# A change to a kernel

A Trainium2 kernel in raw Bass. Each change is traced through the code before it is run; then its result is given, and at the end why.

## The inputs

From the reference program:

~~~python
kernel_name = 'mk_dlrm_tower_d1_rec_r8_2623c5'
~~~

The reference program's inputs, by name, type and shape:

~~~text
dense_ctx: float32 [512, 16]
ids: int32 [512, 40]
tbl_0: float32 [125000, 64]
tbl_1: float32 [12500, 64]
tbl_2: float32 [1000, 64]
tbl_3: float32 [1000, 64]
tbl_4: float32 [1000, 64]
tbl_5: float32 [125000, 64]
tbl_6: float32 [1250, 64]
tbl_7: float32 [12500, 64]
tbl_8: float32 [1250, 64]
tbl_9: float32 [12500, 64]
tbl_10: float32 [12500, 64]
tbl_11: float32 [125000, 64]
tbl_12: float32 [1000, 64]
tbl_13: float32 [12500, 64]
tbl_14: float32 [1250, 64]
tbl_15: float32 [12500, 64]
tbl_16: float32 [1250, 64]
tbl_17: float32 [1000, 64]
tbl_18: float32 [1250, 64]
tbl_19: float32 [1250, 64]
tbl_20: float32 [1250, 64]
tbl_21: float32 [1250, 64]
tbl_22: float32 [1250, 64]
tbl_23: float32 [1250, 64]
tbl_24: float32 [1000, 64]
tbl_25: float32 [1250, 64]
tbl_26: float32 [12500, 64]
tbl_27: float32 [1000, 64]
tbl_28: float32 [1000, 64]
tbl_29: float32 [1000, 64]
tbl_30: float32 [1250, 64]
tbl_31: float32 [1250, 64]
tbl_32: float32 [1000, 64]
tbl_33: float32 [1000, 64]
tbl_34: float32 [1000, 64]
tbl_35: float32 [1000, 64]
tbl_36: float32 [1000, 64]
tbl_37: float32 [1000, 64]
tbl_38: float32 [1250, 64]
tbl_39: float32 [1250, 64]
W_top1: float32 [796, 512]
b_top1: float32 [512]
W_top2: float32 [512, 256]
b_top2: float32 [256]
W_top3: float32 [256, 1]
L0_rec_W: float32 [780, 64, 64]
~~~

## The kernel

This version passes the check below.

~~~python
from contextlib import ExitStack
import concourse.bass as bass
from concourse import mybir
F32 = mybir.dt.float32
I32 = mybir.dt.int32
ALU = mybir.AluOpType
ACT = mybir.ActivationFunctionType
ROWS = 128
BANK = 512
FIELDS = 40
DIM = 64
BATCH = 512
DENSE = 16
CHUNKS = BATCH // ROWS
UNITS = FIELDS // 2
QUAD = 32
ROUND = 4
DUO_SLOTS = 3
PROD_SLOTS = 8
GATHER_SLOTS = 4
W_SLOTS = 10
RAMP = 10
SUBROUNDS = QUAD // 2
DENSE_AT = 104
def pair_index(i, j):
    return i * FIELDS - i * (i + 1) // 2 + (j - i - 1)
HOT_FIELDS = [2, 3, 4, 12]
HOT_UNITS = len(HOT_FIELDS) // 2
LANES = 125
HOT_SLOTS = 3
FIELD_ORDER = HOT_FIELDS + [f for f in range(FIELDS) if f not in HOT_FIELDS]
def fields_of(u):
    return FIELD_ORDER[2 * u], FIELD_ORDER[2 * u + 1]
class Plan:
    def __init__(self):
        self.duos = []
        self.first = [0] * UNITS
        for u in range(UNITS):
            self.first[u] = len(self.duos)
            self.duos += [(k, u, False) for k in range(u)]
            if u % 2:
                self.duos.append((u - 1, u, True))
        self.rounds = len(self.duos) // ROUND
        assert self.rounds * ROUND == len(self.duos)
        self.subrounds = len(self.duos) // 2
        self.blocks = -(-self.subrounds // SUBROUNDS)
        self.tail_rows = 2 * (self.subrounds - SUBROUNDS * (self.blocks - 1))
    def tile_pairs(self, d, half):
        k, l, own = self.duos[d]
        if own:
            a, b = fields_of(l if half else k)
            return ((b, a), None) if half else (None, (a, b))
        i = fields_of(k)[half]
        return tuple((i, j) for j in fields_of(l))
    def last_unit(self, d):
        return self.duos[d][1]
    def place(self, d, half):
        s = d // 2
        return s // SUBROUNDS, 2 * (d % 2) + half, 2 * (s % SUBROUNDS)
    def transposed_at(self, u):
        if u < RAMP:
            return self.first[u]
        return (self.first[u] // ROUND - 1) * ROUND
def dlrm_tower(nc, ids, hot_ids, lane_rows, tables, w1_in, w2_in, head_in, dense_in, w_in, identity, selector, out):
    plan = Plan()
    NBLK = plan.blocks
    H1 = w1_in.shape[2]
    H2 = w2_in.shape[2]
    M1, M2 = H1 // ROWS, H2 // ROWS
    TAIL_K = DENSE_AT + DENSE
    with ExitStack() as ctx:
        def sb(name, shape, dt=F32):
            return ctx.enter_context(nc.sbuf_tensor(name, shape, dt))
        def psum(name, shape):
            return ctx.enter_context(nc.psum_tensor(name, shape, F32))
        def sem(name):
            return ctx.enter_context(nc.semaphore(name))
        ids_sb = sb("ids_sb", [ROWS, CHUNKS, FIELDS], I32)
        ident = sb("ident", [ROWS, ROWS])
        select = sb("select", [ROWS, 2 * QUAD])
        per_lane = lane_rows.shape[1]
        hot_ids_sb = sb("hot_ids_sb", [LANES, HOT_UNITS, 2, BATCH], I32)
        lane_rows_sb = sb("lane_rows_sb", [LANES, per_lane])
        hot_tables = sb("hot_tables", [LANES, HOT_UNITS, 2, per_lane * DIM])
        hot = sb("hot", [LANES, HOT_SLOTS, 2, BATCH])
        gathered = sb("gathered", [ROWS, GATHER_SLOTS, CHUNKS, 2 * DIM])
        x = sb("x", [ROWS, UNITS, BATCH])
        w = sb("w", [ROWS, W_SLOTS, ROUND, ROWS])
        prod = sb("prod", [ROWS, PROD_SLOTS, 2, BATCH])
        zT = sb("zT", [ROWS, NBLK, BATCH])
        w1 = sb("w1", [ROWS, NBLK, H1])
        w2 = sb("w2", [ROWS, M1, H2])
        head = sb("head", [ROWS, M1 + 2 * M2])
        h1 = sb("h1", [ROWS, M1, BATCH])
        h2 = sb("h2", [ROWS, M2, BATCH])
        y_row = sb("y_row", [1, BATCH])
        b1, b2, w3 = head[:, 0:M1], head[:, M1:M1 + M2], head[:, M1 + M2:M1 + 2 * M2]
        y_ps = psum("y_ps", [ROWS, DUO_SLOTS, 2, BANK])
        z_ps = psum("z_ps", [ROWS, BANK])
        t_ps = psum("t_ps", [ROWS, BANK])
        h1_ps = [t_ps[:, :], y_ps[:, 0, 0, :], y_ps[:, 0, 1, :], y_ps[:, 1, 0, :]]
        h2_ps = [y_ps[:, 1, 1, :], y_ps[:, 2, 0, :]]
        out_ps = y_ps[0:1, 2, 1, :]
        assert M1 == len(h1_ps) and M2 == len(h2_ps)
        ids_loaded = sem("ids_loaded")
        ident_loaded = sem("ident_loaded")
        select_loaded = sem("select_loaded")
        head_loaded = sem("head_loaded")
        w1_loaded = sem("w1_loaded")
        dense_loaded = sem("dense_loaded")
        lane_rows_loaded = sem("lane_rows_loaded")
        hot_ids_loaded = [sem(f"hot_ids_loaded{u}") for u in range(HOT_UNITS)]
        hot_tables_loaded = [sem(f"hot_tables_loaded{u}") for u in range(HOT_UNITS)]
        hot_ready = sem("hot_ready")
        hot_used = sem("hot_used")
        w_loaded = [sem(f"w_loaded{s}") for s in range(W_SLOTS)]
        unit_gathered = [sem(f"unit_gathered{s}") for s in range(GATHER_SLOTS)]
        unit_transposed = sem("unit_transposed")
        x_ready = sem("x_ready")
        y_ready = sem("y_ready")
        prod_ready = sem("prod_ready")
        summed = sem("summed")
        z_saved = sem("z_saved")
        tail_saved = sem("tail_saved")
        h1_summed = sem("h1_summed")
        h1_ready = sem("h1_ready")
        h2_summed = sem("h2_summed")
        h2_ready = sem("h2_ready")
        out_summed = sem("out_summed")
        out_ready = sem("out_ready")
        out_stored = sem("out_stored")
        block = ctx.enter_context(nc.Block())
        @block.sync
        def _(sp):
            sp.dma_start(ids_sb[:, :, :], ids).then_inc(ids_loaded, 16)
            for u in range(HOT_UNITS):
                sp.dma_start(hot_ids_sb[:, u, :, :],
                             hot_ids[u:u + 1, :, :].broadcast_to([LANES, 2, BATCH])).then_inc(hot_ids_loaded[u], 16)
            sp.dma_start(ident[:, :], identity).then_inc(ident_loaded, 16)
            for r in range(plan.rounds):
                slot = r % W_SLOTS
                if r == 2:
                    sp.wait_ge(x_ready, 1)
                if r >= W_SLOTS:
                    sp.wait_ge(y_ready, ROUND * (r - W_SLOTS + 1))
                sp.dma_start(w[:, slot, :, :], w_in[:, ROUND * r:ROUND * (r + 1), :]).then_inc(w_loaded[slot], 16)
            sp.wait_ge(out_ready, 1)
            sp.dma_start(out.rearrange("b o -> o b"), y_row[:, :]).then_inc(out_stored, 16)
            sp.wait_ge(out_stored, 16)
        @block.gpsimd
        def _(pool):
            pool.wait_ge(ids_loaded, 16)
            for u in range(HOT_UNITS, UNITS):
                slot = u % GATHER_SLOTS
                if u >= HOT_UNITS + GATHER_SLOTS:
                    pool.wait_ge(unit_transposed, u - HOT_UNITS - GATHER_SLOTS + 1)
                for s, f in enumerate(fields_of(u)):
                    for c in range(CHUNKS):
                        nc.gpsimd.indirect_dma_start(
                            gathered[:, slot, c, s * DIM:(s + 1) * DIM], None, tables[f][:, :],
                            bass.IndirectOffsetOnAxis(ap=ids_sb[:, c, f:f + 1], axis=0),
                        ).then_inc(unit_gathered[slot], 16)
        @block.scalar
        def _(act):
            act.dma_start(lane_rows_sb[:, :], lane_rows).then_inc(lane_rows_loaded, 16)
            for u in range(HOT_UNITS):
                for s, f in enumerate(fields_of(u)):
                    act.dma_start(hot_tables[:, u, s, :],
                                  tables[f].rearrange("(p q) e -> p (q e)", q=per_lane)).then_inc(
                                      hot_tables_loaded[u], 16)
            act.dma_start(select[:, :], selector).then_inc(select_loaded, 16)
            act.dma_start(head[:, :], head_in).then_inc(head_loaded, 16)
            act.dma_start(zT[DENSE_AT:TAIL_K, NBLK - 1, :], dense_in).then_inc(dense_loaded, 16)
            def save_x(u):
                if u < HOT_UNITS:
                    act.wait_ge(hot_used, per_lane * (u + 1))
                else:
                    act.wait_ge(unit_transposed, u - HOT_UNITS + 1)
                nc.scalar.copy(x[:, u, :], t_ps[:, :]).then_inc(x_ready, 1)
            def save_z(b):
                act.wait_ge(summed, SUBROUNDS * (b + 1))
                nc.scalar.copy(zT[:, b, :], z_ps[:, :]).then_inc(z_saved, 1)
            saved = 0
            for d in range(len(plan.duos)):
                for u in range(UNITS):
                    if plan.transposed_at(u) == d:
                        save_x(u)
                if d == ROUND * 12:
                    act.dma_start(w1[:, :, :], w1_in).then_inc(w1_loaded, 16)
                    act.dma_start(w2[:, :, :], w2_in).then_inc(w1_loaded, 16)
                if d % ROUND == 0 and saved < NBLK - 1 and 2 * SUBROUNDS * (saved + 1) <= d - ROUND:
                    save_z(saved)
                    saved += 1
            while saved < NBLK - 1:
                save_z(saved)
                saved += 1
            act.wait_ge(summed, plan.subrounds)
            nc.scalar.copy(zT[0:3 * QUAD, NBLK - 1, :], z_ps[0:3 * QUAD, :]).then_inc(z_saved, 1)
            act.wait_ge(head_loaded, 16)
            for m in range(M1):
                act.wait_ge(h1_summed, m + 1)
                nc.scalar.activation(h1[:, m, :], h1_ps[m], ACT.Relu, bias=b1[:, m:m + 1]).then_inc(h1_ready, 1)
            for m in range(M2):
                act.wait_ge(h2_summed, m + 1)
                nc.scalar.activation(h2[:, m, :], h2_ps[m], ACT.Relu, bias=b2[:, m:m + 1]).then_inc(h2_ready, 1)
            act.wait_ge(out_summed, 1)
            nc.scalar.copy(y_row[:, :], out_ps).then_inc(out_ready, 1)
        @block.vector
        def _(dve):
            dve.wait_ge(lane_rows_loaded, 16)
            for u in range(HOT_UNITS):
                dve.wait_ge(hot_ids_loaded[u], 16)
                for q in range(per_lane):
                    n = per_lane * u + q
                    if n >= HOT_SLOTS:
                        dve.wait_ge(hot_used, n - HOT_SLOTS + 1)
                    nc.vector.tensor_scalar(hot[:, n % HOT_SLOTS, :, :], hot_ids_sb[:, u, :, :],
                                            lane_rows_sb[:, q:q + 1], None, ALU.is_equal).then_inc(hot_ready, 1)
            for d, (k, l, own) in enumerate(plan.duos):
                if d == plan.first[l]:
                    dve.wait_ge(x_ready, l + 1)
                dve.wait_ge(y_ready, d + 1)
                if d >= PROD_SLOTS:
                    dve.wait_ge(summed, (d - PROD_SLOTS) // 2 + 1)
                if own:
                    factor = x[:, k:k + 2, :]
                else:
                    factor = x[:, l:l + 1, :].broadcast_to([ROWS, 2, BATCH])
                nc.vector.tensor_tensor(prod[:, d % PROD_SLOTS, :, :], y_ps[:, d % DUO_SLOTS, :, :], factor,
                                        ALU.mult).then_inc(prod_ready, 1)
            dve.wait_ge(summed, plan.subrounds)
            nc.vector.tensor_copy(zT[3 * QUAD:3 * QUAD + plan.tail_rows, NBLK - 1, :],
                                  z_ps[3 * QUAD:3 * QUAD + plan.tail_rows, :]).then_inc(tail_saved, 1)
        @block.tensor
        def _(pe):
            def pick_unit(u):
                pe.wait_ge(hot_tables_loaded[u], 32)
                if u:
                    pe.wait_ge(x_ready, u)
                for q in range(per_lane):
                    n = per_lane * u + q
                    pe.wait_ge(hot_ready, n + 1)
                    for s in range(2):
                        last = nc.tensor.matmul(t_ps[s * DIM:(s + 1) * DIM, :],
                                                hot_tables[:, u, s, q * DIM:(q + 1) * DIM],
                                                hot[:, n % HOT_SLOTS, s, :], start=q == 0, stop=q == per_lane - 1)
                    last.then_inc(hot_used, 1)
            def transpose_unit(u):
                turn = (u - HOT_UNITS) // GATHER_SLOTS + 1
                pe.wait_ge(unit_gathered[u % GATHER_SLOTS], 16 * 2 * CHUNKS * turn)
                pe.wait_ge(x_ready, u)
                for c in range(CHUNKS):
                    last = nc.tensor.transpose(t_ps[:, c * ROWS:(c + 1) * ROWS],
                                               gathered[:, u % GATHER_SLOTS, c, :], ident[:, :])
                last.then_inc(unit_transposed, 1)
            have = {"x": 0}
            def interact(d):
                k, l, own = plan.duos[d]
                r = d // ROUND
                if d % ROUND == 0:
                    pe.wait_ge(w_loaded[r % W_SLOTS], 16 * (r // W_SLOTS + 1))
                need = (l if own else k) + 1
                if need > have["x"]:
                    pe.wait_ge(x_ready, need)
                    have["x"] = need
                if d >= DUO_SLOTS:
                    pe.wait_ge(prod_ready, d - DUO_SLOTS + 1)
                for half in range(2):
                    rows = slice(half * DIM, half * DIM + DIM)
                    u = k + half if own else k
                    last = nc.tensor.matmul(y_ps[:, d % DUO_SLOTS, half, :], w[rows, r % W_SLOTS, d % ROUND, :],
                                            x[rows, u, :], start=True, stop=True)
                last.then_inc(y_ready, 1)
            def sum_duos(s):
                b, _, row = plan.place(2 * s, 0)
                if row == 0 and b:
                    pe.wait_ge(z_saved, b)
                closes = row == 2 * SUBROUNDS - 2 or s == plan.subrounds - 1
                for d in (2 * s, 2 * s + 1):
                    pe.wait_ge(prod_ready, d + 1)
                for d in (2 * s, 2 * s + 1):
                    for half in range(2):
                        q = plan.place(d, half)[1]
                        last = nc.tensor.matmul(z_ps[q * QUAD:(q + 1) * QUAD, :],
                                                select[:, QUAD - 1 - row:2 * QUAD - 1 - row],
                                                prod[:, d % PROD_SLOTS, half, :], start=row == 0, stop=closes)
                last.then_inc(summed, 1)
            def sum_round(r):
                for s in range(ROUND // 2 * r, ROUND // 2 * (r + 1)):
                    sum_duos(s)
            def layer1(m, blocks):
                for b in blocks:
                    rows = slice(0, TAIL_K if b == NBLK - 1 else ROWS)
                    last = nc.tensor.matmul(h1_ps[m], w1[rows, b, m * ROWS:(m + 1) * ROWS], zT[rows, b, :],
                                            start=(b == 0), stop=(b == NBLK - 1))
                return last
            pe.wait_ge(ident_loaded, 16)
            for d in range(len(plan.duos)):
                for u in range(UNITS):
                    if plan.transposed_at(u) == d:
                        if u < HOT_UNITS:
                            pick_unit(u)
                        else:
                            transpose_unit(u)
                interact(d)
                if d == ROUND - 1:
                    pe.wait_ge(select_loaded, 16)
                if d % ROUND == ROUND - 1 and d >= ROUND:
                    sum_round(d // ROUND - 1)
            pe.wait_ge(w1_loaded, 32)
            pe.wait_ge(z_saved, NBLK - 1)
            layer1(0, range(NBLK - 1))
            sum_round(plan.rounds - 1)
            for m in range(1, M1):
                layer1(m, range(NBLK - 1))
            pe.wait_ge(dense_loaded, 16)
            pe.wait_ge(z_saved, NBLK)
            pe.wait_ge(tail_saved, 1)
            for m in range(M1):
                layer1(m, [NBLK - 1]).then_inc(h1_summed, 1)
            for m in range(M2):
                for k in range(M1):
                    if m == 0:
                        pe.wait_ge(h1_ready, k + 1)
                    last = nc.tensor.matmul(h2_ps[m], w2[:, k, m * ROWS:(m + 1) * ROWS], h1[:, k, :],
                                            start=(k == 0), stop=(k == M1 - 1))
                last.then_inc(h2_summed, 1)
            pe.wait_ge(head_loaded, 16)
            for k in range(M2):
                pe.wait_ge(h2_ready, k + 1)
                last = nc.tensor.matmul(out_ps, w3[:, k:k + 1], h2[:, k, :], start=(k == 0), stop=(k == M2 - 1))
            last.then_inc(out_summed, 1)
def kernel(**inputs):
    import numpy as np
    import concourse.bacc as bacc
    from concourse.bass_utils import run_bass_kernel_spmd
    plan = Plan()
    identity = np.eye(ROWS, dtype=np.float32)
    selector = np.zeros((ROWS, 2 * QUAD), np.float32)
    selector[:DIM, QUAD - 1] = 1.0
    selector[DIM:, QUAD] = 1.0
    W = np.asarray(inputs["L0_rec_W"])
    w_rows = np.zeros((ROWS, len(plan.duos), ROWS), np.float32)
    W_top1 = np.asarray(inputs["W_top1"])
    w1_rows = np.zeros((ROWS, plan.blocks, W_top1.shape[1]), np.float32)
    for d in range(len(plan.duos)):
        for half in range(2):
            b, q, row = plan.place(d, half)
            for side, pair in enumerate(plan.tile_pairs(d, half)):
                if pair is None:
                    continue
                i, j = pair
                p = pair_index(min(i, j), max(i, j))
                w_rows[half * DIM:(half + 1) * DIM, d, side * DIM:(side + 1) * DIM] = W[p] if i < j else W[p].T
                w1_rows[q * QUAD + row + side, b] = W_top1[p]
    pairs = FIELDS * (FIELDS - 1) // 2
    w1_rows[DENSE_AT:DENSE_AT + DENSE, plan.blocks - 1] = W_top1[pairs:]
    def by_rows(a):
        a = np.asarray(a)
        return a.reshape(-1, ROWS, a.shape[-1] if a.ndim > 1 else 1).transpose(1, 0, 2)
    w2_rows = by_rows(inputs["W_top2"])
    head = np.concatenate([by_rows(inputs[n])[:, :, 0] for n in ("b_top1", "b_top2", "W_top3")], axis=1)
    nc = bacc.Bacc("TRN2", target_bir_lowering=False, num_devices=1)
    arrays = {}
    def given(name, array):
        array = np.ascontiguousarray(array)
        arrays[name] = array
        return nc.dram_tensor(name, array.shape, mybir.dt.from_np(array.dtype), kind="ExternalInput").ap()
    hot_rows = inputs[f"tbl_{HOT_FIELDS[0]}"].shape[0]
    lane_rows = np.arange(hot_rows, dtype=np.float32).reshape(LANES, -1)
    hot_ids = np.asarray(inputs["ids"])[:, HOT_FIELDS].T.reshape(HOT_UNITS, 2, BATCH)
    tables = [given(f"in_tbl_{f}", inputs[f"tbl_{f}"]) for f in range(FIELDS)]
    ids = given("ids_rows", np.asarray(inputs["ids"]).reshape(CHUNKS, ROWS, FIELDS).transpose(1, 0, 2))
    out = nc.dram_tensor("out_0", (BATCH, 1), F32, kind="ExternalOutput").ap()
    dlrm_tower(nc, ids, given("hot_ids", hot_ids), given("lane_rows", lane_rows), tables, given("w1_rows", w1_rows), given("w2_rows", w2_rows), given("head_rows", head),
               given("dense_rows", np.asarray(inputs["dense_ctx"]).T), given("w_rows", w_rows),
               given("identity", identity), given("selector", selector), out)
    r = run_bass_kernel_spmd(nc, [arrays], core_ids=[0])
    return r.results[0]["out_0"]
~~~

## The check

Each version is built for the chip and then run in the instruction-level simulator with its race detector on. The run must end, and the outputs must be finite and agree with the reference within bounds. A version can fail by a data race, a semaphore race, a deadlock, NaN or inf, wrong values, a read of memory that it has not written, or a refusal by the build. The simulator fills memory that was never written with NaN and refuses most reads of bytes that still belong to an earlier tile.

## Change 1, to the kernel above

~~~diff
--- before.py
+++ after.py
@@ -16,12 +16,16 @@
 QUAD = 32
 ROUND = 4
 DUO_SLOTS = 3
-PROD_SLOTS = 8
+PROD_ROUNDS = 4
+PROD_SLOTS = PROD_ROUNDS * ROUND
+LAG = 2
 GATHER_SLOTS = 4
-W_SLOTS = 10
-RAMP = 10
-SUBROUNDS = QUAD // 2
+W_SLOTS = 8
+PAIRED = 12
+QUADS = (UNITS - PAIRED) // 2
+BLOCK_ROUNDS = QUAD // 4
 DENSE_AT = 104
+GATHERS_A_ROUND = 2
 def pair_index(i, j):
     return i * FIELDS - i * (i + 1) // 2 + (j - i - 1)
 HOT_FIELDS = [2, 3, 4, 12]
@@ -33,34 +37,61 @@
     return FIELD_ORDER[2 * u], FIELD_ORDER[2 * u + 1]
 class Plan:
     def __init__(self):
-        self.duos = []
-        self.first = [0] * UNITS
-        for u in range(UNITS):
-            self.first[u] = len(self.duos)
-            self.duos += [(k, u, False) for k in range(u)]
+        pairs = []
+        for u in range(PAIRED):
+            pairs += [("pair", k, u) for k in range(u)]
             if u % 2:
-                self.duos.append((u - 1, u, True))
-        self.rounds = len(self.duos) // ROUND
-        assert self.rounds * ROUND == len(self.duos)
-        self.subrounds = len(self.duos) // 2
-        self.blocks = -(-self.subrounds // SUBROUNDS)
-        self.tail_rows = 2 * (self.subrounds - SUBROUNDS * (self.blocks - 1))
+                pairs.append(("own", u - 1, u))
+        assert len(pairs) % ROUND == 0
+        self.rounds = [pairs[i:i + ROUND] for i in range(0, len(pairs), ROUND)]
+        self.quad_start = []
+        inside = []
+        for c in range(QUADS):
+            u = PAIRED + 2 * c
+            self.quad_start.append(len(self.rounds))
+            inside += [("pair", u, u + 1), ("own", u, u + 1)]
+            if len(inside) == ROUND:
+                self.rounds.append(inside)
+                inside = []
+            for k in range(0, u, 2):
+                self.rounds.append([("low", k, c), ("low", k + 1, c), ("high", k, c), ("high", k + 1, c)])
+        assert not inside
+        self.duos = [d for r in self.rounds for d in r]
+        self.blocks = -(-len(self.rounds) // BLOCK_ROUNDS)
+        self.tail_rows = 4 * (len(self.rounds) - BLOCK_ROUNDS * (self.blocks - 1))
+        left = CHUNKS * 2 * (UNITS - PAIRED)
+        self.added = []
+        for r in range(self.quad_start[0], len(self.rounds)):
+            left -= GATHERS_A_ROUND
+            if self.is_quad(r) and (left <= 0 or r % 2 == 0):
+                self.added.append(r)
+    def is_quad(self, r):
+        return self.rounds[r][0][0] == "low"
+    def first_round(self, u):
+        if u >= PAIRED:
+            return self.quad_start[(u - PAIRED) // 2]
+        return next(d for d, duo in enumerate(self.duos) if u in duo[1:]) // ROUND
+    def transposed_at(self, u):
+        if u >= PAIRED:
+            return ROUND * (self.first_round(u) - 2 + u % 2)
+        return next(d for d, (kind, k, c) in enumerate(self.duos) if c == u)
     def tile_pairs(self, d, half):
-        k, l, own = self.duos[d]
-        if own:
-            a, b = fields_of(l if half else k)
-            return ((b, a), None) if half else (None, (a, b))
+        kind, k, c = self.duos[d]
+        if kind == "own":
+            a, b = fields_of(c if half else k)
+            return ((b, a, slice(0, DIM)), None) if half else (None, (a, b, slice(0, DIM)))
         i = fields_of(k)[half]
-        return tuple((i, j) for j in fields_of(l))
-    def last_unit(self, d):
-        return self.duos[d][1]
+        if kind == "pair":
+            return tuple((i, j, slice(0, DIM)) for j in fields_of(c))
+        part = slice(0, DIM // 2) if kind == "low" else slice(DIM // 2, DIM)
+        u = PAIRED + 2 * c
+        return tuple((i, j, part) for j in fields_of(u) + fields_of(u + 1))
     def place(self, d, half):
-        s = d // 2
-        return s // SUBROUNDS, 2 * (d % 2) + half, 2 * (s % SUBROUNDS)
-    def transposed_at(self, u):
-        if u < RAMP:
-            return self.first[u]
-        return (self.first[u] // ROUND - 1) * ROUND
+        r, n = divmod(d, ROUND)
+        row = 4 * (r % BLOCK_ROUNDS)
+        if not self.is_quad(r):
+            row += 2 * (n // 2)
+        return r // BLOCK_ROUNDS, 2 * (n % 2) + half, row
 def dlrm_tower(nc, ids, hot_ids, lane_rows, tables, w1_in, w2_in, head_in, dense_in, w_in, identity, selector, out):
     plan = Plan()
     NBLK = plan.blocks
@@ -77,7 +108,7 @@
             return ctx.enter_context(nc.semaphore(name))
         ids_sb = sb("ids_sb", [ROWS, CHUNKS, FIELDS], I32)
         ident = sb("ident", [ROWS, ROWS])
-        select = sb("select", [ROWS, 2 * QUAD])
+        select = sb("select", [ROWS, 2, 2 * QUAD])
         per_lane = lane_rows.shape[1]
         hot_ids_sb = sb("hot_ids_sb", [LANES, HOT_UNITS, 2, BATCH], I32)
         lane_rows_sb = sb("lane_rows_sb", [LANES, per_lane])
@@ -85,15 +116,16 @@
         hot = sb("hot", [LANES, HOT_SLOTS, 2, BATCH])
         gathered = sb("gathered", [ROWS, GATHER_SLOTS, CHUNKS, 2 * DIM])
         x = sb("x", [ROWS, UNITS, BATCH])
+        x_quad = sb("x_quad", [ROWS, 2 * QUADS, BATCH])
         w = sb("w", [ROWS, W_SLOTS, ROUND, ROWS])
         prod = sb("prod", [ROWS, PROD_SLOTS, 2, BATCH])
         zT = sb("zT", [ROWS, NBLK, BATCH])
         w1 = sb("w1", [ROWS, NBLK, H1])
         w2 = sb("w2", [ROWS, M1, H2])
         head = sb("head", [ROWS, M1 + 2 * M2])
-        h1 = sb("h1", [ROWS, M1, BATCH])
-        h2 = sb("h2", [ROWS, M2, BATCH])
         y_row = sb("y_row", [1, BATCH])
+        h1 = [prod[:, m // 2, m % 2, :] for m in range(M1)]
+        h2 = [prod[:, M1 // 2 + m // 2, m % 2, :] for m in range(M2)]
         b1, b2, w3 = head[:, 0:M1], head[:, M1:M1 + M2], head[:, M1 + M2:M1 + 2 * M2]
         y_ps = psum("y_ps", [ROWS, DUO_SLOTS, 2, BANK])
         z_ps = psum("z_ps", [ROWS, BANK])
@@ -117,8 +149,10 @@
         unit_gathered = [sem(f"unit_gathered{s}") for s in range(GATHER_SLOTS)]
         unit_transposed = sem("unit_transposed")
         x_ready = sem("x_ready")
+        quad_ready = sem("quad_ready")
         y_ready = sem("y_ready")
         prod_ready = sem("prod_ready")
+        added = sem("added")
         summed = sem("summed")
         z_saved = sem("z_saved")
         tail_saved = sem("tail_saved")
@@ -137,7 +171,7 @@
                 sp.dma_start(hot_ids_sb[:, u, :, :],
                              hot_ids[u:u + 1, :, :].broadcast_to([LANES, 2, BATCH])).then_inc(hot_ids_loaded[u], 16)
             sp.dma_start(ident[:, :], identity).then_inc(ident_loaded, 16)
-            for r in range(plan.rounds):
+            for r in range(len(plan.rounds)):
                 slot = r % W_SLOTS
                 if r == 2:
                     sp.wait_ge(x_ready, 1)
@@ -150,16 +184,34 @@
         @block.gpsimd
         def _(pool):
             pool.wait_ge(ids_loaded, 16)
-            for u in range(HOT_UNITS, UNITS):
+            def gather(g):
+                u, part = divmod(g, 2 * CHUNKS)
+                s, c = divmod(part, CHUNKS)
+                f = fields_of(u)[s]
                 slot = u % GATHER_SLOTS
-                if u >= HOT_UNITS + GATHER_SLOTS:
+                if part == 0 and u >= HOT_UNITS + GATHER_SLOTS:
                     pool.wait_ge(unit_transposed, u - HOT_UNITS - GATHER_SLOTS + 1)
-                for s, f in enumerate(fields_of(u)):
-                    for c in range(CHUNKS):
-                        nc.gpsimd.indirect_dma_start(
-                            gathered[:, slot, c, s * DIM:(s + 1) * DIM], None, tables[f][:, :],
-                            bass.IndirectOffsetOnAxis(ap=ids_sb[:, c, f:f + 1], axis=0),
-                        ).then_inc(unit_gathered[slot], 16)
+                nc.gpsimd.indirect_dma_start(
+                    gathered[:, slot, c, s * DIM:(s + 1) * DIM], None, tables[f][:, :],
+                    bass.IndirectOffsetOnAxis(ap=ids_sb[:, c, f:f + 1], axis=0),
+                ).then_inc(unit_gathered[slot], 16)
+            gathers = 2 * CHUNKS * UNITS
+            g = 2 * CHUNKS * HOT_UNITS
+            while g < 2 * CHUNKS * (PAIRED + 2):
+                gather(g)
+                g += 1
+            for r in range(plan.quad_start[0], len(plan.rounds)):
+                for _ in range(GATHERS_A_ROUND):
+                    if g < gathers:
+                        gather(g)
+                        g += 1
+                if r in plan.added:
+                    for n in range(2):
+                        low = (ROUND * r + n) % PROD_SLOTS
+                        high = low + 2
+                        pool.wait_ge(prod_ready, ROUND * r + n + 3)
+                        nc.gpsimd.tensor_tensor(prod[:, low, :, :], prod[:, low, :, :], prod[:, high, :, :],
+                                                ALU.add).then_inc(added, 1)
         @block.scalar
         def _(act):
             act.dma_start(lane_rows_sb[:, :], lane_rows).then_inc(lane_rows_loaded, 16)
@@ -168,7 +220,7 @@
                     act.dma_start(hot_tables[:, u, s, :],
                                   tables[f].rearrange("(p q) e -> p (q e)", q=per_lane)).then_inc(
                                       hot_tables_loaded[u], 16)
-            act.dma_start(select[:, :], selector).then_inc(select_loaded, 16)
+            act.dma_start(select[:, :, :], selector).then_inc(select_loaded, 16)
             act.dma_start(head[:, :], head_in).then_inc(head_loaded, 16)
             act.dma_start(zT[DENSE_AT:TAIL_K, NBLK - 1, :], dense_in).then_inc(dense_loaded, 16)
             def save_x(u):
@@ -177,32 +229,36 @@
                 else:
                     act.wait_ge(unit_transposed, u - HOT_UNITS + 1)
                 nc.scalar.copy(x[:, u, :], t_ps[:, :]).then_inc(x_ready, 1)
+                if u >= PAIRED:
+                    act.wait_ge(x_ready, u + 1)
+                    for s in range(2):
+                        for h in range(2):
+                            n = 2 * (u % 2) + s
+                            last = nc.scalar.copy(x_quad[n * QUAD:(n + 1) * QUAD, u - PAIRED - u % 2 + h, :],
+                                                  x[s * DIM + h * QUAD:s * DIM + (h + 1) * QUAD, u, :])
+                    last.then_inc(quad_ready, 1)
             def save_z(b):
-                act.wait_ge(summed, SUBROUNDS * (b + 1))
+                act.wait_ge(summed, BLOCK_ROUNDS * (b + 1))
                 nc.scalar.copy(zT[:, b, :], z_ps[:, :]).then_inc(z_saved, 1)
-            saved = 0
-            for d in range(len(plan.duos)):
-                for u in range(UNITS):
-                    if plan.transposed_at(u) == d:
-                        save_x(u)
-                if d == ROUND * 12:
+            for r in range(len(plan.rounds)):
+                for d in range(ROUND * r, ROUND * (r + 1)):
+                    for u in range(UNITS):
+                        if plan.transposed_at(u) == d:
+                            save_x(u)
+                if r == 12:
                     act.dma_start(w1[:, :, :], w1_in).then_inc(w1_loaded, 16)
                     act.dma_start(w2[:, :, :], w2_in).then_inc(w1_loaded, 16)
-                if d % ROUND == 0 and saved < NBLK - 1 and 2 * SUBROUNDS * (saved + 1) <= d - ROUND:
-                    save_z(saved)
-                    saved += 1
-            while saved < NBLK - 1:
-                save_z(saved)
-                saved += 1
-            act.wait_ge(summed, plan.subrounds)
+                if (r - LAG) % BLOCK_ROUNDS == BLOCK_ROUNDS - 1 and r >= LAG:
+                    save_z((r - LAG) // BLOCK_ROUNDS)
+            act.wait_ge(summed, len(plan.rounds))
             nc.scalar.copy(zT[0:3 * QUAD, NBLK - 1, :], z_ps[0:3 * QUAD, :]).then_inc(z_saved, 1)
             act.wait_ge(head_loaded, 16)
             for m in range(M1):
                 act.wait_ge(h1_summed, m + 1)
-                nc.scalar.activation(h1[:, m, :], h1_ps[m], ACT.Relu, bias=b1[:, m:m + 1]).then_inc(h1_ready, 1)
+                nc.scalar.activation(h1[m], h1_ps[m], ACT.Relu, bias=b1[:, m:m + 1]).then_inc(h1_ready, 1)
             for m in range(M2):
                 act.wait_ge(h2_summed, m + 1)
-                nc.scalar.activation(h2[:, m, :], h2_ps[m], ACT.Relu, bias=b2[:, m:m + 1]).then_inc(h2_ready, 1)
+                nc.scalar.activation(h2[m], h2_ps[m], ACT.Relu, bias=b2[:, m:m + 1]).then_inc(h2_ready, 1)
             act.wait_ge(out_summed, 1)
             nc.scalar.copy(y_row[:, :], out_ps).then_inc(out_ready, 1)
         @block.vector
@@ -216,19 +272,29 @@
                         dve.wait_ge(hot_used, n - HOT_SLOTS + 1)
                     nc.vector.tensor_scalar(hot[:, n % HOT_SLOTS, :, :], hot_ids_sb[:, u, :, :],
                                             lane_rows_sb[:, q:q + 1], None, ALU.is_equal).then_inc(hot_ready, 1)
-            for d, (k, l, own) in enumerate(plan.duos):
-                if d == plan.first[l]:
-                    dve.wait_ge(x_ready, l + 1)
+            have = {"x": 0, "quads": 0}
+            for d, (kind, k, c) in enumerate(plan.duos):
+                r = d // ROUND
+                if kind in ("low", "high"):
+                    if c >= have["quads"]:
+                        have["quads"] = c + 1
+                        dve.wait_ge(quad_ready, 2 * have["quads"])
+                    n = 2 * c if kind == "low" else 2 * c + 1
+                    factor = x_quad[:, n:n + 1, :].broadcast_to([ROWS, 2, BATCH])
+                else:
+                    if c >= have["x"]:
+                        have["x"] = c + 1
+                        dve.wait_ge(x_ready, have["x"])
+                    if kind == "own":
+                        factor = x[:, k:k + 2, :]
+                    else:
+                        factor = x[:, c:c + 1, :].broadcast_to([ROWS, 2, BATCH])
                 dve.wait_ge(y_ready, d + 1)
-                if d >= PROD_SLOTS:
-                    dve.wait_ge(summed, (d - PROD_SLOTS) // 2 + 1)
-                if own:
-                    factor = x[:, k:k + 2, :]
-                else:
-                    factor = x[:, l:l + 1, :].broadcast_to([ROWS, 2, BATCH])
+                if d % ROUND == 0 and r >= PROD_ROUNDS:
+                    dve.wait_ge(summed, r - PROD_ROUNDS + 1)
                 nc.vector.tensor_tensor(prod[:, d % PROD_SLOTS, :, :], y_ps[:, d % DUO_SLOTS, :, :], factor,
                                         ALU.mult).then_inc(prod_ready, 1)
-            dve.wait_ge(summed, plan.subrounds)
+            dve.wait_ge(summed, len(plan.rounds))
             nc.vector.tensor_copy(zT[3 * QUAD:3 * QUAD + plan.tail_rows, NBLK - 1, :],
                                   z_ps[3 * QUAD:3 * QUAD + plan.tail_rows, :]).then_inc(tail_saved, 1)
         @block.tensor
@@ -255,11 +321,11 @@
                 last.then_inc(unit_transposed, 1)
             have = {"x": 0}
             def interact(d):
-                k, l, own = plan.duos[d]
+                kind, k, c = plan.duos[d]
                 r = d // ROUND
                 if d % ROUND == 0:
                     pe.wait_ge(w_loaded[r % W_SLOTS], 16 * (r // W_SLOTS + 1))
-                need = (l if own else k) + 1
+                need = (c if kind == "own" else k) + 1
                 if need > have["x"]:
                     pe.wait_ge(x_ready, need)
                     have["x"] = need
@@ -267,27 +333,31 @@
                     pe.wait_ge(prod_ready, d - DUO_SLOTS + 1)
                 for half in range(2):
                     rows = slice(half * DIM, half * DIM + DIM)
-                    u = k + half if own else k
+                    u = k + half if kind == "own" else k
                     last = nc.tensor.matmul(y_ps[:, d % DUO_SLOTS, half, :], w[rows, r % W_SLOTS, d % ROUND, :],
                                             x[rows, u, :], start=True, stop=True)
                 last.then_inc(y_ready, 1)
-            def sum_duos(s):
-                b, _, row = plan.place(2 * s, 0)
+            def sum_round(r):
+                b, _, row = plan.place(ROUND * r, 0)
+                quad = plan.is_quad(r)
                 if row == 0 and b:
                     pe.wait_ge(z_saved, b)
-                closes = row == 2 * SUBROUNDS - 2 or s == plan.subrounds - 1
-                for d in (2 * s, 2 * s + 1):
-                    pe.wait_ge(prod_ready, d + 1)
-                for d in (2 * s, 2 * s + 1):
+                closes = row == QUAD - 4 or r == len(plan.rounds) - 1
+                if r in plan.added:
+                    pe.wait_ge(added, 2 * (plan.added.index(r) + 1))
+                    duos = range(ROUND * r, ROUND * r + 2)
+                else:
+                    pe.wait_ge(prod_ready, ROUND * (r + 1))
+                    duos = range(ROUND * r, ROUND * (r + 1))
+                for d in duos:
                     for half in range(2):
-                        q = plan.place(d, half)[1]
+                        _, q, row = plan.place(d, half)
                         last = nc.tensor.matmul(z_ps[q * QUAD:(q + 1) * QUAD, :],
-                                                select[:, QUAD - 1 - row:2 * QUAD - 1 - row],
-                                                prod[:, d % PROD_SLOTS, half, :], start=row == 0, stop=closes)
+                                                select[:, 1 if quad else 0, QUAD - row:2 * QUAD - row],
+                                                prod[:, d % PROD_SLOTS, half, :],
+                                                start=(r % BLOCK_ROUNDS == 0 and d < ROUND * r + 2),
+                                                stop=closes and d >= duos[-1] - 1)
                 last.then_inc(summed, 1)
-            def sum_round(r):
-                for s in range(ROUND // 2 * r, ROUND // 2 * (r + 1)):
-                    sum_duos(s)
             def layer1(m, blocks):
                 for b in blocks:
                     rows = slice(0, TAIL_K if b == NBLK - 1 else ROWS)
@@ -295,22 +365,25 @@
                                             start=(b == 0), stop=(b == NBLK - 1))
                 return last
             pe.wait_ge(ident_loaded, 16)
-            for d in range(len(plan.duos)):
-                for u in range(UNITS):
-                    if plan.transposed_at(u) == d:
-                        if u < HOT_UNITS:
-                            pick_unit(u)
-                        else:
-                            transpose_unit(u)
-                interact(d)
-                if d == ROUND - 1:
+            for r in range(len(plan.rounds)):
+                for d in range(ROUND * r, ROUND * (r + 1)):
+                    for u in range(UNITS):
+                        if plan.transposed_at(u) == d:
+                            if u < HOT_UNITS:
+                                pick_unit(u)
+                            else:
+                                transpose_unit(u)
+                    interact(d)
+                if r == LAG:
                     pe.wait_ge(select_loaded, 16)
-                if d % ROUND == ROUND - 1 and d >= ROUND:
-                    sum_round(d // ROUND - 1)
+                if r >= LAG:
+                    sum_round(r - LAG)
+            sum_round(len(plan.rounds) - LAG)
             pe.wait_ge(w1_loaded, 32)
             pe.wait_ge(z_saved, NBLK - 1)
             layer1(0, range(NBLK - 1))
-            sum_round(plan.rounds - 1)
+            for r in range(len(plan.rounds) - LAG + 1, len(plan.rounds)):
+                sum_round(r)
             for m in range(1, M1):
                 layer1(m, range(NBLK - 1))
             pe.wait_ge(dense_loaded, 16)
@@ -322,13 +395,13 @@
                 for k in range(M1):
                     if m == 0:
                         pe.wait_ge(h1_ready, k + 1)
-                    last = nc.tensor.matmul(h2_ps[m], w2[:, k, m * ROWS:(m + 1) * ROWS], h1[:, k, :],
+                    last = nc.tensor.matmul(h2_ps[m], w2[:, k, m * ROWS:(m + 1) * ROWS], h1[k],
                                             start=(k == 0), stop=(k == M1 - 1))
                 last.then_inc(h2_summed, 1)
             pe.wait_ge(head_loaded, 16)
             for k in range(M2):
                 pe.wait_ge(h2_ready, k + 1)
-                last = nc.tensor.matmul(out_ps, w3[:, k:k + 1], h2[:, k, :], start=(k == 0), stop=(k == M2 - 1))
+                last = nc.tensor.matmul(out_ps, w3[:, k:k + 1], h2[k], start=(k == 0), stop=(k == M2 - 1))
             last.then_inc(out_summed, 1)
 def kernel(**inputs):
     import numpy as np
@@ -336,9 +409,10 @@
     from concourse.bass_utils import run_bass_kernel_spmd
     plan = Plan()
     identity = np.eye(ROWS, dtype=np.float32)
-    selector = np.zeros((ROWS, 2 * QUAD), np.float32)
-    selector[:DIM, QUAD - 1] = 1.0
-    selector[DIM:, QUAD] = 1.0
+    selector = np.zeros((ROWS, 2, 2 * QUAD), np.float32)
+    for e in range(ROWS):
+        selector[e, 0, QUAD + e // DIM] = 1.0
+        selector[e, 1, QUAD + e // QUAD] = 1.0
     W = np.asarray(inputs["L0_rec_W"])
     w_rows = np.zeros((ROWS, len(plan.duos), ROWS), np.float32)
     W_top1 = np.asarray(inputs["W_top1"])
@@ -349,9 +423,10 @@
             for side, pair in enumerate(plan.tile_pairs(d, half)):
                 if pair is None:
                     continue
-                i, j = pair
+                i, j, part = pair
                 p = pair_index(min(i, j), max(i, j))
-                w_rows[half * DIM:(half + 1) * DIM, d, side * DIM:(side + 1) * DIM] = W[p] if i < j else W[p].T
+                n = part.stop - part.start
+                w_rows[half * DIM:(half + 1) * DIM, d, side * n:(side + 1) * n] = (W[p] if i < j else W[p].T)[:, part]
                 w1_rows[q * QUAD + row + side, b] = W_top1[p]
     pairs = FIELDS * (FIELDS - 1) // 2
     w1_rows[DENSE_AT:DENSE_AT + DENSE, plan.blocks - 1] = W_top1[pairs:]
~~~

### Trace

1. The diff in order.
 - Constants: PROD_SLOTS 16, LAG 2, W_SLOTS 8, PAIRED 12, QUADS 4, BLOCK_ROUNDS 8, GATHERS_A_ROUND 2.
 - `Plan`: rounds of kinds pair/own/low/high, `added`, a new `place`, a new `transposed_at`.
 - Buffers: `select` [128,2,64], `x_quad` [128,8,512], `prod` doubled, `h1` and `h2` become views of `prod`.
 - Semaphores: `quad_ready`, `added`.
 - Pool: gathers interleaved with adds in `prod`.
 - ACT: `x_quad` copies, `save_z` by rounds. DVE: factor choice, `summed` per round. PE: `sum_round` with LAG. Host: selector and w rows.

2. Plan. Units 0..11 give 66 pair duos plus 6 own: 72, so 18 rounds. c=0: u=12, quad_start 18, `inside` holds 2, then 6 rounds of k=0,2..10 (18..23). c=1: u=14, quad_start 24; `inside` reaches 4, round 24 is appended, then 7 rounds (25..31). c=2: u=16, quad_start 32, 8 rounds (32..39). c=3: u=18, quad_start 40, round 40 mixed, 9 rounds (41..49). The total is 50 rounds and 200 duos. Blocks = ceil(50/8) = 7; tail_rows = 4*(50-48) = 8. The old plan had 210 duos, 105 subrounds, 7 blocks, so w1 shape is alike. Tail partitions 96..103 precede DENSE_AT 104. Pair coverage: units 12 and 13 interact through round 24, 16 and 17 through round 40; all pairs appear.

3. `transposed_at`. For u<12, the first duo with c==u: u=0 has none in pair form, and "own" (0,1) has c=1. But low duos have c=0 as quad index: `self.duos` tuples with c==u include ("low",k,0). For u=0 the first c==0 is d=72. Is unit 0 then picked at d=72? Duo 0 is ("pair",0,1) with c=1, and `interact(0)` needs x_ready 1. PE at d=0: transposed_at(1)=0, so `pick_unit(1)` runs with `pe.wait_ge(x_ready, 1)`, which unit 0's save must give. Is there truly no pair with c=0? `for u in range(PAIRED): pairs += [("pair", k, u) for k in range(u)]` gives nothing for u=0, and the own entries have u odd. The generator is therefore satisfied first by round 18, d=72, ("low",0,0).

4. That is followed on PE. Loop d=0: u=0 has transposed_at 72, so it is skipped; u=1 has 0, since duo 0 is ("pair",0,1). `if u < HOT_UNITS: pick_unit(u)` runs for u=1: wait hot_tables_loaded[1] ≥ 32 (two DMAs, met), then `if u: pe.wait_ge(x_ready, u)` with u=1. x_ready starts at 0, and its only increment is `nc.scalar.copy(x[:, u, :], t_ps[:, :]).then_inc(x_ready, 1)` in `save_x`.

5. ACT on the same plan: at r=0, d=0 only `save_x(1)` is called, waiting `hot_used` ≥ per_lane*2. hot_used is incremented only in `pick_unit`, after the x_ready wait in the unit 1 case, and unit 0's call sits at d=72. So does any other party raise hot_used? DVE only waits on it: its hot loop issues n=0..2 and from n=3 waits hot_used ≥ 1 if per_lane allows. No other line increments it. PE waits for ACT, ACT waits for PE.

6. Recheck of the generator expression: `next(d for d, (kind, k, c) in enumerate(self.duos) if c == u)`. For u=0, entries 0..71 have c in 1..11: d=0 (pair 0,1) c=1, d=1 ("own",0,1) c=1, d=2 (pair,0,2) c=2 and so on. The low entries of c=0 start at round 18: `("low", k, c)` with k=0. Round 18 is d=72. The result is 72, not 0, and no StopIteration. `first_round` matches on `duo[1:]`, which would have found unit 0 at d=0, but it is used by `transposed_at` only for u >= PAIRED. The suspicion stands.

7. Could the build stop earlier? `first_round` calls `is_quad`, using rounds only. In `Plan.__init__`, `self.is_quad(r)` is called once `self.rounds` is full. `left` = 4*2*8 = 64, going to 62 at r=18; is_quad(18) with r even adds 18, and 24 and 40 are excluded. No error.

8. Space per partition in KiB: x 40, x_quad 16, prod 16*4=64, w 8*2=16 (8 slots × 4 × 128 × 4 B), zT 14, w1 7*H1*4 with H1=512 (M1=4) 14, w2 4*256*4=4, gathered 4*4*128*4=8, hot 3*4=12, hot_ids_sb 2*2*2=8, hot_tables 2*2*per_lane*256 B = per_lane KiB, small pieces ids 0.6, ident 0.5, select 0.5, y_row 2. The sum without hot_tables is 199.6 KiB plus head and lane rows of under 0.2. The usable figure in the Trainium skill's SBUF page is about 208 KiB, so per_lane up to about 8 fits. per_lane is table rows / 125, which the code does not state. The old version: x 40, w 20, prod 32, h1 8, h2 4 against now w 16, prod 64, x_quad 16: growth 16-4+32-12+0.25 = 32.25 KiB. The fit is left open here; a space refusal remains possible but is not shown.

9. New operands, briefly. Copies to `x_quad` start at partitions 0/32/64/96 over 32 rows, from sources at s*64+h*32: quadrant starts. The Pool add takes SBUF `prod` only, so PSUM is not touched, as the PSUM page requires. `select` slice at row 28: 4..36, within 64; row 0: 32..64. Selector column 32+e//32 lands in output row + e//32. These are sound.

10. `start` flags: in a block's first round, d < ROUND*r+2 starts quadrants 0..3, and the later duos accumulate; in pair rounds row 0 covers the first two duos and row 2 is added onto the zeroed rows. No fault there. `h1` views of `prod` slots 0,1 are written after h1_summed, which follows the last sums on PE.

11. Weighing. The certain event is at d=0: PE sits on x_ready ≥ 1 in `pick_unit(1)` before its first matmul, ACT sits on hot_used ≥ 2*per_lane, and SP stops at r=2 on x_ready ≥ 1. This holds on every schedule, because it is program order within PE and ACT. A space refusal would precede it only if per_lane were large. The forecast is a hang.

Verdict before the run: it deadlocks (chance of passing: 3 in 100).

### Result

The version deadlocked.

~~~text
DeadlockException: Deadlock detected!
simulate(): machine quiescent with 21 timeline(s) still parked — deadlock:
  core 0 I-1288: parked on SemWait { wait: SyncWait { sync_type: semaphore, id: 126, ant_name: Some("x_ready"), wait_mode: sem_ge_imm, wait_value: Some(1), wait_reg: None }, receive_overhead_ns: 12 }
  core 0 I-253: parked on SemWait { wait: SyncWait { sync_type: semaphore, id: 125, ant_name: Some("unit_transposed"), wait_mode: sem_ge_imm, wait_value: Some(1), wait_reg: None }, receive_overhead_ns: 8 }
  core 0 I-59: parked on SemWait { wait: SyncWait { sync_type: semaphore, id: 126, ant_name: Some("x_ready"), wait_mode: sem_ge_imm, wait_value: Some(1), wait_reg: None }, receive_overhead_ns: 0 }
  core 0 I-672: parked on SemWait { wait: SyncWait { sync_type: semaphore, id: 112, ant_name: Some("hot_used"), wait_mode: sem_ge_imm, wait_value: Some(16), wait_reg: None }, receive_overhead_ns: 8 }
[cut]
~~~

## Trying a fix

Steps 3 to 5 found it: `x_ready` at 1 stays 0, and `hot_used` at 16 is unit 1's save, 8 lanes times 2. Unit 0 must be placed by either member of a duo. Behind it, round 32's Pool add precedes unit 17's last gathers; these must come earlier.

~~~diff
--- before.py
+++ after.py
@@ -75,5 +75,5 @@
         if u >= PAIRED:
             return ROUND * (self.first_round(u) - 2 + u % 2)
-        return next(d for d, (kind, k, c) in enumerate(self.duos) if c == u)
+        return next(d for d, (kind, k, c) in enumerate(self.duos) if u in (k, c))
     def tile_pairs(self, d, half):
         kind, k, c = self.duos[d]
@@ -198,5 +198,5 @@
             gathers = 2 * CHUNKS * UNITS
             g = 2 * CHUNKS * HOT_UNITS
-            while g < 2 * CHUNKS * (PAIRED + 2):
+            while g < 2 * CHUNKS * (PAIRED + 4):
                 gather(g)
                 g += 1
~~~

Units 0 and 1 both come at duo 0, in order. Unpatched, unit 17's gathers fill Pool rounds 30 to 33, yet PE needs them at duo 124 in round 31, while the add of round 32 waits for 132 products: a second cycle. Starting two units earlier puts them in rounds 22 to 25. Units 14 and 15 then wait only for units 10 and 11. Space and add counts stay; an unseen race in the new buffers remains possible. Chance of passing: 87 in 100.

The patched version passed the check.

The check passes, so the reported hang is gone. Both edits ran together, so the run does not prove that the second was needed; the patched version was not run on a chip. In the try, "8 lanes times 2" misnames the 8: it is `per_lane`, the table rows on each of the 125 lanes. Round 32 has two adds, which wait for 131 and 132 products; both counts include duo 124. The patch cures the fault. It gives up the interleaving of 16 gathers, of units 14 and 15, with the rounds. Issuing each round's adds behind the gathers due for the next transposes would also mend the Pool order.

## Why change 1 failed

The deciding rule comes from the code: a wait needs an increment that can be reached without passing that wait. Before the change, `self.first[0]`, which is 0, protected unit 0's place. Pool runs its queue in order, so a gather may not stand behind an add whose input needs that gather. A chip would hang too: the Trainium skill's page on hangs lists unsatisfiable semaphore waits as a cause.

The trace in hindsight. The forecast of a hang was right, and steps 3 to 5 decided it.

Step 2 is false in "The old plan had 210 duos, 105 subrounds": 190 pair duos plus 10 own make 200 duos and 100 subrounds. Blocks stay 7. Step 7 is false in "`first_round` calls `is_quad`": it reads only `quad_start` and `duos`. The step's finding of no build error holds, since `__init__` calls `is_quad` after `self.rounds` is full.

The message settles step 8's open doubt. With per_lane 8, `hot_tables` takes 8 KiB. The total is about 207.7 KiB, and the version did reach the simulator.

No step traced Pool's gathers against its adds, so the later unit 17 cycle was missed; the patched version does not have it.

To carry over. When a schedule entry gains a new kind, check every search over its fields for an item that only another field names and for a field that now means something else, and run the first unit by hand. In an in-order queue, check that no instruction stands behind a wait that depends on that instruction, as a gather does behind an add whose input needs it.
